# A change to a kernel

A Trainium2 kernel in Tile for eight cores. Each change is traced through the code before it is run; then its result is given, and at the end why.

## The inputs

From the reference program:

~~~python
kernel_name = 'mk_perceiver_d1_seqx_r2_476550'
~~~

The reference program's inputs, by name, type and shape, before any split over the cores:

~~~text
x: bfloat16 [1, 512, 512]
ctx_1024: bfloat16 [1, 8192, 512]
L0_xattn_in_proj_weight: bfloat16 [1536, 512]
L0_xattn_in_proj_bias: bfloat16 [1536]
L0_xattn_out_proj_weight: bfloat16 [512, 512]
L0_xattn_out_proj_bias: bfloat16 [512]
L0_attn_in_proj_weight: bfloat16 [1536, 512]
L0_attn_in_proj_bias: bfloat16 [1536]
L0_attn_out_proj_weight: bfloat16 [512, 512]
L0_attn_out_proj_bias: bfloat16 [512]
L0_ffn_W_gate: bfloat16 [512, 8]
L0_ffn_W_in: bfloat16 [8, 512, 2048]
L0_ffn_b_in: bfloat16 [8, 2048]
L0_ffn_W_out: bfloat16 [8, 2048, 512]
L0_ffn_b_out: bfloat16 [8, 512]
~~~

## The kernel

This version passes the check below.

~~~python
from concourse import mybir
import concourse.bass as bass
F32 = mybir.dt.float32
BF = mybir.dt.bfloat16
I32 = mybir.dt.int32
U32 = mybir.dt.uint32
AF = mybir.ActivationFunctionType
OP = mybir.AluOpType
AX = mybir.AxisListType
ET = mybir.EngineType
PSUM = bass.MemoryType.PSUM
GROUPS = [list(range(8))]
SCALE = 1.0 / float(32.0 ** 0.5)
EPS = 1e-5
BIG = 4096.0
def input_shard_spec():
    return {}
def kernel(tc, ins, outs):
    nc = tc.nc
    V, A, G, T, S = nc.vector, nc.scalar, nc.gpsimd, nc.tensor, nc.sync
    xw = ins["L0_xattn_in_proj_weight"]
    xbias = ins["L0_xattn_in_proj_bias"]
    ctx = ins["ctx_1024"][0]
    x_in = ins["x"][0]
    with (
        tc.tile_pool(name="cst", bufs=1) as cst,
        tc.tile_pool(name="wk", bufs=2) as wk,
        tc.tile_pool(name="ps", bufs=1, space=PSUM) as ps,
    ):
        def psS():
            return ps.tile([128, 3, 512], F32, tag="S", name="S", bufs=2)
        def psM():
            return ps.tile([128, 512], F32, tag="M", name="M", bufs=1)
        def psMb():
            return ps.tile([128, 8, 128], BF, tag="M", name="Mb", bufs=1)
        def psA():
            return ps.tile([128, 512], F32, tag="acc", name="acc", bufs=1)
        iotaJ = cst.tile([128, 128], F32, name="iotaJ")
        G.iota(iotaJ[:], [[1, 128]], base=0, channel_multiplier=0, allow_small_or_imprecise_dtypes=True)
        iotaP = cst.tile([128, 1], F32, name="iotaP")
        G.iota(iotaP[:], [[0, 1]], base=0, channel_multiplier=1, allow_small_or_imprecise_dtypes=True)
        mhalf = cst.tile([128, 1], F32, name="mhalf")
        G.memset(mhalf[:], -0.5)
        onesb = cst.tile([128, 128], BF, name="onesb")
        V.memset(onesb[:], 1.0)
        Vaug = cst.tile([128, 8, 16, 33], BF, name="Vaug")
        G.memset(Vaug[:, :, :, 32:33], 1.0)
        payA = cst.tile([128, 3, 528], BF, name="payA")
        pay3 = cst.tile([128, 532], BF, name="pay3")
        G.memset(pay3[:, 528:532], 0.0)
        pay = [payA[:, 0], payA[:, 1], payA[:, 2], pay3[:]]
        xs = cst.tile([128, 4, 512], BF, name="xs")
        WkT = cst.tile([128, 4, 512], BF, name="WkT")
        WqT = cst.tile([128, 4, 512], BF, name="WqT")
        WvT = cst.tile([128, 4, 512], BF, name="WvT")
        cT = cst.tile([128, 4, 1024], BF, name="cT")
        bqk = cst.tile([128, 2, 4], BF, name="bqk")
        bv_bc = cst.tile([128, 512], BF, name="bv_bc")
        with tc.manual_schedule(engines={ET.SP, ET.Activation}):
            S.dma_start_transpose(WkT[:, :, 0:128], xw[512:640, :])
            A.dma_start(out=xs[:, 0], in_=x_in[0:128, :])
            S.dma_start_transpose(WqT[:, :, 0:128], xw[0:128, :])
            A.dma_start(out=xs[:, 1], in_=x_in[128:256, :])
            pid_s = S.partition_id()
            S.dma_start_transpose(cT[:, :, 0:512], ctx[bass.ds(pid_s * 1024, 512), :])
            A.dma_start(out=bqk[:], in_=xbias[0:1024].rearrange("(s c p) -> p s c", p=128, s=2), allow_slow_non_contiguous=True)
            S.dma_start_transpose(cT[:, :, 512:1024], ctx[bass.ds(pid_s * 1024 + 512, 512), :])
            A.dma_start(out=xs[:, 2:4], in_=x_in[256:512, :].rearrange("(t p) e -> p t e", p=128))
            A.dma_start(out=bv_bc[:], in_=xbias[1024:1536].unsqueeze(0).to_broadcast([128, 512]))
            dmy = cst.tile([1, 1], F32, name="dmy")
            A.activation(dmy[:], onesb[0:1, 0:1], AF.Exp)
            S.dma_start_transpose(WvT[:], xw[1024:1536, :])
            S.dma_start_transpose(WkT[:, :, 128:512], xw[640:1024, :])
            S.dma_start_transpose(WqT[:, :, 128:512], xw[128:512, :])
            Wo2Tr = cst.tile([128, 4, 64], BF, name="Wo2Tr")
            S.dma_start_transpose(Wo2Tr[:], ins["L0_attn_out_proj_weight"][bass.ds(pid_s * 64, 64), :])
            xT = wk.tile([128, 4, 512], BF, name="xT", tag="bigB", bufs=1)
            S.dma_start_transpose(xT[:], x_in[:, :])
            WoT = cst.tile([128, 4, 512], BF, name="WoT")
            S.dma_start_transpose(WoT[:], ins["L0_xattn_out_proj_weight"][:, :])
            xs48 = cst.tile([48, 512], BF, name="xs48")
            for t in range(3):
                S.dma_start(out=xs48[16 * t:16 * t + 16, :], in_=x_in[bass.ds(pid_s * 16 + 128 * t, 16), :])
            Wv2 = cst.tile([128, 4, 512], BF, name="Wv2")
            aw = ins["L0_attn_in_proj_weight"].rearrange("(c j t d) e -> t j d c e", t=3, d=32, j=4)[2]
            ab = ins["L0_attn_in_proj_bias"].rearrange("(c j t d) -> t j d c", t=3, d=32, j=4)[2]
            bv2 = cst.tile([128, 4], BF, name="bv2")
            for j in range(4):
                S.dma_start(out=Wv2[32 * j:32 * j + 32, :], in_=aw[j])
            bo_col = cst.tile([128, 4], BF, name="bo_col")
            S.dma_start(out=bo_col[:], in_=ins["L0_xattn_out_proj_bias"].rearrange("(c p) -> p c", p=128), allow_slow_non_contiguous=True)
            Won = wk.tile([128, 4, 512], BF, name="Won", tag="bigA", bufs=1)
            S.dma_start(out=Won[:], in_=ins["L0_xattn_out_proj_weight"].rearrange("(c p) h -> p c h", p=128))
            for j in range(4):
                S.dma_start(out=bv2[32 * j:32 * j + 32, :], in_=ab[j], allow_slow_non_contiguous=True)
            Wo2n = wk.tile([128, 4, 512], BF, name="Wo2n", bufs=1)
            S.dma_start(out=Wo2n[:], in_=ins["L0_attn_out_proj_weight"].rearrange("(c p) v -> p c v", p=128))
            bo2_col = cst.tile([128, 4], BF, name="bo2_col")
            S.dma_start(out=bo2_col[:], in_=ins["L0_attn_out_proj_bias"].rearrange("(c p) -> p c", p=128), allow_slow_non_contiguous=True)
            bo2r = cst.tile([1, 64], BF, name="bo2r")
            S.dma_start(out=bo2r[:], in_=ins["L0_attn_out_proj_bias"][bass.ds(pid_s * 64, 64)].unsqueeze(0))
            bo_row = cst.tile([1, 512], BF, name="bo_row")
            S.dma_start(out=bo_row[:], in_=ins["L0_xattn_out_proj_bias"][:].unsqueeze(0))
            Wg = cst.tile([128, 4, 8], BF, name="Wg")
            S.dma_start(out=Wg[:], in_=ins["L0_ffn_W_gate"].rearrange("(c p) e -> p c e", p=128))
            rowb = cst.tile([1, 512], BF, name="rowb")
            S.dma_start(out=rowb[:], in_=ins["L0_ffn_b_out"][bass.ds(pid_s, 1), :])
            b_in = cst.tile([1, 2048], BF, name="b_in")
            S.dma_start(out=b_in[:], in_=ins["L0_ffn_b_in"][bass.ds(pid_s, 1), :])
            Win = cst.tile([128, 4, 2048], BF, name="Win")
            S.dma_start(out=Win[:], in_=ins["L0_ffn_W_in"][bass.ds(pid_s, 1)].rearrange("o (c p) m -> p (o c) m", p=128))
            Wout = cst.tile([128, 16, 512], BF, name="Wout")
            S.dma_start(out=Wout[:], in_=ins["L0_ffn_W_out"][bass.ds(pid_s, 1)].rearrange("o (m p) d -> p (o m) d", p=128))
        pid_v = V.partition_id()
        def rsqrt(var, n):
            v = wk.tile([128, n], F32, name="rs_v", tag=f"rs_v{n}")
            V.tensor_scalar(v[:], var, EPS, None, OP.add)
            yi = wk.tile([128, n], I32, name="rs_i", tag=f"rs_i{n}")
            V.tensor_scalar(yi[:], v[:].bitcast(I32), -0.5, float(0x5F3759DF), OP.mult, OP.add)
            y = yi[:].bitcast(F32)
            for _ in range(2):
                t = wk.tile([128, n], F32, name="rs_t", tag=f"rs_t{n}")
                if n == 1:
                    V.scalar_tensor_tensor(t[:], y, v[:], y, OP.mult, OP.mult)
                else:
                    V.tensor_tensor(t[:], y, y, OP.mult)
                    V.tensor_tensor(t[:], t[:], v[:], OP.mult)
                V.tensor_scalar(t[:], t[:], -0.5, 1.5, OP.mult, OP.add)
                y2 = wk.tile([128, n], F32, name="rs_y", tag=f"rs_y{n}", bufs=3)
                V.tensor_tensor(y2[:], y, t[:], OP.mult)
                y = y2[:]
            return y
        def layernorm(dst, src, pool=False):
            st = wk.tile([128, 6], F32, name="bn_s", bufs=4)
            V.bn_stats(st[:], src)
            mv = wk.tile([128, 2], F32, name="bn_m", bufs=4)
            V.bn_aggr(mv[:], st[:])
            if pool:
                ve = wk.tile([128, 1], F32, name="bn_e", bufs=4)
                V.tensor_scalar(ve[:], mv[:, 1:2], EPS, None, OP.add)
                rt = wk.tile([128, 1], F32, name="bn_r", bufs=4)
                G.tensor_tensor(rt[:], ve[:], mhalf[:], OP.pow)
                r = rt[:]
            else:
                r = rsqrt(mv[:, 1:2], 1)
            V.tensor_scalar(dst, src, mv[:, 0:1], r, OP.subtract, OP.mult)
        def transpose4(src, name, eng=None):
            pt = psMb()
            for c in range(4):
                T.transpose(pt[:, c], src[:, c * 128:(c + 1) * 128], ident[:])
            dst = wk.tile([128, 4, 128], BF, name=name)
            V.tensor_copy(dst[:], pt[:, 0:4])
            return dst
        xnT = cst.tile([128, 4, 512], BF, name="xnT")
        KT = cst.tile([128, 4, 1024], BF, name="KT")
        QT = cst.tile([128, 4, 512], BF, name="QT")
        xn = {}
        def ln_x(t):
            xn[t] = wk.tile([128, 512], BF, name="xn", bufs=4)
            layernorm(xn[t][:], xs[:, t], pool=True)
        def tr_x(t):
            pt = psMb()
            for c in range(4):
                T.transpose(pt[:, c], xn[t][:, c * 128:(c + 1) * 128], ident[:])
            V.tensor_copy(xnT[:, :, t * 128:(t + 1) * 128], pt[:, 0:4])
        def k_proj(g, n):
            m = psM()
            for c in range(4):
                T.matmul(m[:], lhsT=WkT[:, c, g * 128:(g + 1) * 128], rhs=cT[:, c, n * 512:(n + 1) * 512], start=(c == 0), stop=(c == 3))
            V.tensor_scalar(KT[:, g, n * 512:(n + 1) * 512], m[:], bqf[:, 1, g:g + 1], None, OP.add)
        def q_proj(g, q0, q1):
            m = psM()
            n = (q1 - q0) * 128
            for c in range(4):
                T.matmul(m[:, 0:n], lhsT=WqT[:, c, g * 128:(g + 1) * 128], rhs=xnT[:, c, q0 * 128:q1 * 128], start=(c == 0), stop=(c == 3))
            V.tensor_scalar(QT[:, g, q0 * 128:q1 * 128], m[:, 0:n], bqf[:, 0, g:g + 1], None, OP.add)
        last_pro = [None]
        def after(ins, prev, why):
            tc.add_manual_dep(ins.ins, prev.ins.name, mybir.DependencyInfo(mybir.DependencyClass.NoSync, mybir.DependencyReason.DATA), reason=why)
        def v_proj(g, n):
            m = psM()
            for k in range(4):
                kt = n * 4 + k
                for c in range(4):
                    mm = T.matmul(m[:, k * 128:(k + 1) * 128], lhsT=cT[:, c, kt * 128:(kt + 1) * 128], rhs=WvT[:, c, g * 128:(g + 1) * 128], start=(c == 0), stop=(c == 3))
            V.tensor_tensor(Vaug[:, n * 4:n * 4 + 4, 4 * g:4 * g + 4, 0:32], m[:].rearrange("p (k h d) -> p k h d", d=32, h=4),
                            bv_bc[:, g * 128:(g + 1) * 128].rearrange("p (h d) -> p h d", d=32).unsqueeze(1).to_broadcast([128, 4, 4, 32]), OP.add)
        banks = [(qb, g, hf, j) for g in range(4) for qb in (0, 1, 2) for hf in range(2) for j in range(4)]
        banks += [(qb, g, hf, j) for qb in (3,) for g in range(4) for hf in range(2) for j in range(4)]
        units = [banks[i:i + 3] for i in range(0, 128, 3)]
        accs = {}
        last_exp = [None]
        def emit_qk(u):
            s = psS()
            n = len(units[u])
            for kt in range(4):
                for b, (qb, g, hf, j) in enumerate(units[u]):
                    k0 = (hf * 4 + kt) * 128
                    T.matmul(s[:, b, kt * 128:(kt + 1) * 128], lhsT=KT[32 * j:32 * j + 32, g, k0:k0 + 128],
                             rhs=QT[32 * j:32 * j + 32, g, qb * 128:(qb + 1) * 128], start=True, stop=True)
            p = wk.tile([128, 3, 512], BF, name="P", bufs=4)
            last_exp[0] = A.activation(p[:, 0:n], s[:, 0:n], AF.Exp, scale=SCALE)
            return p
        def emit_av(p, b, bank):
            qb, g, hf, j = bank
            if hf == 0 and j == 0:
                accs[qb, g] = psA()
            ac = accs[qb, g]
            for kt in range(4):
                T.matmul(ac[:, j * 33:(j + 1) * 33], lhsT=p[:, b, kt * 128:(kt + 1) * 128], rhs=Vaug[:, hf * 4 + kt, 4 * g + j, :],
                         start=(hf == 0 and kt == 0), stop=(hf == 1 and kt == 3), skip_group_check=True)
            if hf == 1 and j == 3:
                av = ac[:, 0:132].rearrange("p (h d) -> p h d", d=33)
                ev = (lambda o, i: A.copy(o, i)) if (qb == 3 and g == 3) else (lambda o, i: V.tensor_copy(o, i))
                ev(pay[qb][:, g * 128:(g + 1) * 128].rearrange("p (h d) -> p h d", d=32), av[:, :, 0:32])
                ev(pay[qb][:, 512 + 4 * g:516 + 4 * g], av[:, :, 32])
                if g == 3 and qb == 2:
                    reduce_own()
                if g == 3 and qb == 3:
                    gather_partials(3)
                return True
            return False
        parts = {}
        def exchange(out, src, **pat):
            read = [src] if "reduce" in pat else []
            with tc.collective(replica_groups=GROUPS, shared_outs=[out], shared_ins=read, sems=1) as cc:
                (r,) = cc.sems
                n = cc.remote_dma_broadcast_einops(out, src, remote_sem=r, **pat)
                cc.wait_inc(r, n, acquire=[out], acquire_for_writing=read)
        own8 = []
        def reduce_own():
            own8.append(cst.tile([48, 528], BF, name="own8"))
            exchange(own8[0][:], payA[:], reduce="R (S a) t f -> S (t a) f", op=OP.add)
        def gather_partials(qb):
            every = wk.tile([128, 8, 532], BF, name="parts", tag="parts", bufs=3)
            exchange(every[:], pay3[:], repeat="R p f -> S p R f")
            parts[qb] = every
        payW = cst.tile([128, 6, 64], BF, name="payW")
        payB = cst.tile([128, 3, 64], BF, name="payB")
        base48 = cst.tile([48, 8, 64], BF, name="base48")
        WcTr = cst.tile([128, 4, 64], BF, name="WcTr")
        allW = cst.tile([128, 8, 6, 64], BF, name="allW")
        def center_v(c):
            if True:
                st = wk.tile([128, 6], F32, name="bn_s", bufs=4)
                V.bn_stats(st[:], Wv2[:, c])
                mv = wk.tile([128, 2], F32, name="bn_m", bufs=4)
                V.bn_aggr(mv[:], st[:])
                V.tensor_scalar(Wv2[:, c], Wv2[:, c], mv[:, 0:1], None, OP.subtract)
        def w_comb():
            m = psM()
            for ec in range(4):
                for c in range(4):
                    T.matmul(m[:, ec * 64:(ec + 1) * 64], lhsT=Wv2[:, c, ec * 128:(ec + 1) * 128], rhs=Wo2Tr[:, c, :], start=(c == 0), stop=(c == 3))
            for c in range(4):
                T.matmul(m[:, 256:320], lhsT=bv2[:, c:c + 1].to_broadcast([128, 128]), rhs=Wo2Tr[:, c, :], start=(c == 0), stop=False)
            T.matmul(m[:, 256:320], lhsT=onesb[0:1, :], rhs=bo2r[:], start=False, stop=True)
            V.tensor_copy(WcTr[:], m[:, 0:256].rearrange("p (c f) -> p c f", f=64))
            V.tensor_copy(payW[:, 5], m[:, 256:320])
        def g_comb():
            m = psM()
            for hc in range(4):
                for c in range(4):
                    T.matmul(m[:, hc * 64:(hc + 1) * 64], lhsT=Won[:, c, hc * 128:(hc + 1) * 128], rhs=WcTr[:, c, :], start=(c == 0), stop=(c == 3))
            for t in range(4):
                for c in range(4):
                    T.matmul(m[:, 256 + t * 64:256 + (t + 1) * 64], lhsT=xT[:, c, t * 128:(t + 1) * 128], rhs=WcTr[:, c, :], start=(c == 0), stop=False)
                for c in range(4):
                    T.matmul(m[:, 256 + t * 64:256 + (t + 1) * 64], lhsT=bo_col[:, c:c + 1].to_broadcast([128, 128]), rhs=WcTr[:, c, :], start=False, stop=(c == 3))
            V.tensor_copy(payW[:, 0:4], m[:, 0:256].rearrange("p (c f) -> p c f", f=64))
            V.tensor_copy(payB[:], m[:, 256:448].rearrange("p (c f) -> p c f", f=64))
            V.tensor_copy(payW[:, 4], m[:, 448:512])
            exchange(allW[:], payW[:], repeat="R p a f -> S p R a f")
            exchange(base48[:], payB[:], rearrange="R (S a) t f -> S (t a) R f")
        GX = cst.tile([128, 4, 32], BF, name="GX")
        TH = cst.tile([128, 4, 16], BF, name="TH")
        GO = cst.tile([128, 4, 32], BF, name="GO")
        lgx = cst.tile([128, 2, 2, 8], F32, name="lgx")
        x48T = cst.tile([128, 4, 48], BF, name="x48T")
        bcw = cst.tile([128, 8], F32, name="bcw")
        def hilo(dst, ps_ap, shape, name):
            f = wk.tile(shape, F32, name=name, bufs=1)
            V.tensor_copy(f[:], ps_ap[0])
            V.tensor_tensor(f[:], f[:], ps_ap[1], OP.add)
            V.tensor_copy(dst[0], f[:])
            V.tensor_tensor(dst[1], f[:], dst[0], OP.subtract)
        def gate1():
            m = psM()
            for c in range(4):
                T.matmul(m[:, 0:8], lhsT=onesb[:], rhs=Wg[:, c, :], start=(c == 0), stop=(c == 3))
            mean = wk.tile([128, 8], F32, name="wgm", bufs=1)
            V.tensor_scalar(mean[:], m[:, 0:8], 1.0 / 512, None, OP.mult)
            f = wk.tile([128, 4, 8], F32, name="wgf", bufs=1)
            V.tensor_tensor(f[:], Wg[:], mean[:].unsqueeze(1).to_broadcast([128, 4, 8]), OP.subtract)
            V.tensor_copy(GX[:, :, 0:8], f[:])
            V.tensor_tensor(GX[:, :, 8:16], f[:], GX[:, :, 0:8], OP.subtract)
        def gate2():
            m = psM()
            for vc in range(4):
                for c in range(4):
                    T.matmul(m[:, vc * 16:(vc + 1) * 16], lhsT=Wo2n[:, c, vc * 128:(vc + 1) * 128], rhs=GX[:, c, 0:16], start=(c == 0), stop=(c == 3))
            mv = m[:, 0:64].rearrange("p (v e) -> p v e", e=16)
            hilo((TH[:, :, 0:8], TH[:, :, 8:16]), (mv[:, :, 0:8], mv[:, :, 8:16]), [128, 4, 8], "thf")
        def gate3():
            m = psM()
            for ec in range(4):
                for c in range(4):
                    T.matmul(m[:, ec * 16:(ec + 1) * 16], lhsT=Wv2[:, c, ec * 128:(ec + 1) * 128], rhs=TH[:, c, :], start=(c == 0), stop=(c == 3))
            for c in range(4):
                T.matmul(m[:, 64:80], lhsT=bv2[:, c:c + 1].to_broadcast([128, 128]), rhs=TH[:, c, :], start=(c == 0), stop=False)
            for c in range(4):
                T.matmul(m[:, 64:80], lhsT=bo2_col[:, c:c + 1].to_broadcast([128, 128]), rhs=GX[:, c, 0:16], start=False, stop=(c == 3))
            mv = m[:, 0:64].rearrange("p (v e) -> p v e", e=16)
            hilo((GX[:, :, 16:24], GX[:, :, 24:32]), (mv[:, :, 0:8], mv[:, :, 8:16]), [128, 4, 8], "gxf")
            V.tensor_copy(bcw[:], m[:, 64:72])
            V.tensor_tensor(bcw[:], bcw[:], m[:, 72:80], OP.add)
        def gate4():
            m = psM()
            for hc in range(4):
                for c in range(4):
                    T.matmul(m[:, hc * 32:(hc + 1) * 32], lhsT=Won[:, c, hc * 128:(hc + 1) * 128], rhs=GX[:, c, :], start=(c == 0), stop=(c == 3))
            for t in range(2):
                n = 48 if t == 0 else 128
                for c in range(4):
                    T.matmul(m[0:n, 128 + t * 32:128 + (t + 1) * 32], lhsT=x48T[:, c, :] if t == 0 else xT[:, c, 384:512], rhs=GX[:, c, :], start=(c == 0), stop=False)
                for c in range(4):
                    T.matmul(m[0:n, 128 + t * 32:128 + (t + 1) * 32], lhsT=bo_col[:, c:c + 1].to_broadcast([128, n]), rhs=GX[:, c, :], start=False, stop=(c == 3))
            gv = m[:, 0:128].rearrange("p (h k i e) -> p h k i e", h=4, k=2, i=2)
            gd = GO[:].rearrange("p h (k i e) -> p h k i e", k=2, i=2)
            for k in range(2):
                hilo((gd[:, :, k, 0, :], gd[:, :, k, 1, :]), (gv[:, :, k, 0, :], gv[:, :, k, 1, :]), [128, 4, 8], f"gof{k}")
            for t in range(2):
                n = 48 if t == 0 else 128
                xv = m[0:n, 128 + t * 32:160 + t * 32].rearrange("p (k i e) -> p k i e", k=2, i=2)
                V.tensor_copy(lgx[0:n, t], xv[:, :, 0, :])
                V.tensor_tensor(lgx[0:n, t], lgx[0:n, t], xv[:, :, 1, :], OP.add)
                V.tensor_tensor(lgx[0:n, t, 0, :], lgx[0:n, t, 0, :], bcw[0:n], OP.add)
        def x48_tr():
            pt = psMb()
            for c in range(4):
                T.transpose(pt[:, c, 0:48], xs48[:, c * 128:(c + 1) * 128], ident[0:48, 0:48])
            V.tensor_copy(x48T[:], pt[:, 0:4, 0:48])
        payX = cst.tile([48, 780], F32, name="payX")
        allX = cst.tile([128, 3, 780], F32, name="allX")
        x2_3 = cst.tile([128, 512], F32, name="x2_3")
        x2n_3 = cst.tile([128, 512], BF, name="x2n_3")
        mask_3 = cst.tile([128, 8], BF, name="mask_3")
        comb_3 = cst.tile([128, 8], F32, name="comb_3")
        x2 = [allX[:, t, 0:512] for t in range(3)] + [x2_3[:]]
        x2n = [allX[:, t, 512:768].bitcast(BF) for t in range(3)] + [x2n_3[:]]
        mask = [allX[:, t, 768:772].bitcast(BF) for t in range(3)] + [mask_3[:]]
        comb = [allX[:, t, 772:780] for t in range(3)] + [comb_3[:]]
        posm = cst.tile([128, 4, 8], F32, name="posm")
        sel = cst.tile([128, 4, 128], BF, name="sel")
        def rs(var):
            n = var.shape[0]
            ve = wk.tile([n, 1], F32, name=f"bn_e{n}", bufs=4)
            V.tensor_scalar(ve[:], var, EPS, None, OP.add)
            rt = wk.tile([n, 1], F32, name=f"bn_r{n}", bufs=4)
            G.tensor_tensor(rt[:], ve[:], mhalf[0:n], OP.pow)
            return rt[:]
        def stats(src):
            n = src.shape[0]
            st = wk.tile([n, 6], F32, name=f"bn_s{n}", bufs=4)
            V.bn_stats(st[:], src)
            mv = wk.tile([n, 2], F32, name=f"bn_m{n}", bufs=4)
            V.bn_aggr(mv[:], st[:])
            return mv
        def x1_mm(xps, n, oT, res):
            T.matmul(xps, lhsT=onesb[0:1, 0:n], rhs=bo_row[:], start=True, stop=False)
            T.matmul(xps, lhsT=ident[0:n, 0:n], rhs=res, start=False, stop=False)
            for c in range(4):
                T.matmul(xps, lhsT=oT[:, c, :], rhs=WoT[:, c, :], start=False, stop=(c == 3))
        def u_mm(m, n, oT, base):
            T.matmul(m, lhsT=ident[0:n, 0:n], rhs=base, start=True, stop=False)
            for c in range(4):
                T.matmul(m, lhsT=oT[:, c, :], rhs=allW[:, :, c, :], start=False, stop=(c == 3))
        def g_mm(g, n, oT):
            for c in range(4):
                T.matmul(g[0:n, 0:32], lhsT=oT[:, c, :], rhs=GO[:, c, :], start=(c == 0), stop=(c == 3))
        def mk_x1b(x1b, xps, n):
            V.tensor_tensor(x1b.rearrange("p (r f) -> p r f", f=64), xps.rearrange("p (r f) -> p r f", f=64), allW[0:n, :, 5, :], OP.add)
        def logits(g, n, lx, r1, mdst):
            gv = g[0:n, 0:32].rearrange("p (k i e) -> p k i e", k=2, i=2)
            ab = wk.tile([n, 2, 8], F32, name=f"ab{n}", bufs=1)
            V.tensor_tensor(ab[:], gv[:, :, 0, :], lx, OP.add)
            V.tensor_tensor(ab[:], ab[:], gv[:, :, 1, :], OP.add)
            lg = wk.tile([n, 8], F32, name=f"lg{n}", bufs=1)
            V.scalar_tensor_tensor(lg[:], ab[:, 1, :], r1, ab[:, 0, :], OP.mult, OP.add)
            mx = wk.tile([n, 8], F32, name=f"mx{n}", bufs=1)
            V.max(mx[:], lg[:])
            V.tensor_scalar(mdst, lg[:], mx[:, 1:2], None, OP.is_ge)
            return lg, mx
        def weights(lg, mx, r2, msk, cdst, n):
            sm = wk.tile([n, 1], F32, name=f"sm{n}", bufs=1)
            V.tensor_tensor(sm[:], mx[:, 0:1], mx[:, 1:2], OP.add)
            ar = wk.tile([n, 8], F32, name=f"ar{n}", bufs=1)
            V.tensor_scalar(ar[:], lg[:], 2.0, sm[:], OP.mult, OP.subtract)
            V.tensor_scalar(ar[:], ar[:], r2, 0.5, OP.mult, OP.mult)
            th = wk.tile([n, 8], F32, name=f"th{n}", bufs=1)
            A.activation(th[:], ar[:], AF.Tanh)
            V.tensor_scalar(th[:], th[:], 0.5, 0.5, OP.mult, OP.add)
            V.tensor_tensor(cdst, th[:], msk, OP.mult)
        def positions(qbs):
            p = psA()
            off = wk.tile([128, len(qbs), 8], F32, name=f"off{len(qbs)}", bufs=1)
            for i, qb in enumerate(qbs):
                second = qb % 2 == 1
                T.matmul(p[:, i * 8:i * 8 + 8], lhsT=tri[:], rhs=mask[qb], start=True, stop=not second)
                if second:
                    T.matmul(p[:, i * 8:i * 8 + 8], lhsT=onesb[:], rhs=mask[qb - 1], start=False, stop=True)
                V.tensor_scalar(off[:, i], mask[qb], -BIG, BIG, OP.mult, OP.add)
            V.tensor_tensor(posm[:, qbs[0]:qbs[0] + len(qbs)], p[:, 0:8 * len(qbs)].rearrange("p (i e) -> p i e", e=8), off[:], OP.add)
            for qb in qbs:
                V.tensor_scalar(sel[:, qb], iotaJ[:], posm[:, qb, bass.ds(pid_v, 1)], None, OP.is_equal)
        def chain_own():
            n = 48
            ov = own8[0]
            rl = wk.tile([48, 16], F32, name="rl48", bufs=1)
            V.reciprocal(rl[:], ov[:, 512:528])
            on = wk.tile([48, 512], BF, name="on", bufs=1)
            V.tensor_tensor(on[:].rearrange("p (h d) -> p h d", d=32), ov[:, 0:512].rearrange("p (h d) -> p h d", d=32), rl[:].unsqueeze(2).to_broadcast([48, 16, 32]), OP.mult)
            yield 3
            pt = psMb()
            for c in range(4):
                T.transpose(pt[:, c, 0:48], on[:, c * 128:(c + 1) * 128], ident[0:48, 0:48])
            oT = wk.tile([128, 4, 48], BF, name="oT48", bufs=1)
            V.tensor_copy(oT[:], pt[:, 0:4, 0:48])
            yield 1
            m = psM()
            xps = m[0:48, :]
            x1_mm(xps, 48, oT, xs48[:])
            mv = stats(xps)
            r1 = rs(mv[:, 1:2])
            x1b = wk.tile([48, 512], F32, name="x1b48", tag="x1b", bufs=1)
            mk_x1b(x1b[:], xps, 48)
            yield 1
            m = psM()
            u_mm(m[0:48, :], 48, oT, base48[:])
            x2o = payX[:, 0:512]
            V.scalar_tensor_tensor(x2o, m[0:48, :], r1, x1b[:], OP.mult, OP.add)
            mv2 = stats(x2o)
            yield 1
            g = psM()
            g_mm(g, 48, oT)
            r2 = rs(mv2[:, 1:2])
            mo = payX[:, 768:772].bitcast(BF)
            lg, mx = logits(g, 48, lgx[0:48, 0], r1, mo)
            V.tensor_scalar(payX[:, 512:768].bitcast(BF), x2o, mv2[:, 0:1], r2, OP.subtract, OP.mult)
            weights(lg, mx, r2, mo, payX[:, 772:780], 48)
            exchange(allX[:], payX[:], repeat="R (t a) f -> S (R a) t f", sizes={"t": 3})
        def chain3():
            qb = 3
            pt = parts[qb]
            ls = wk.tile([128, 16], F32, name="ls", bufs=1)
            V.tensor_reduce(ls[:], pt[:, :, 512:528].rearrange("p r h -> p h r"), AX.X, OP.add)
            rl = wk.tile([128, 16], F32, name="rl", bufs=1)
            V.reciprocal(rl[:], ls[:])
            rh = wk.tile([128, 512], BF, name="rh", bufs=1)
            V.tensor_copy(rh[:].rearrange("p (h d) -> p h d", d=32), rl[:].unsqueeze(2).to_broadcast([128, 16, 32]))
            big = psS()
            lps, sps, xps = big[:, 0], big[:, 1], big[:, 2]
            for c in range(4):
                for r in range(8):
                    T.matmul(sps[:, c * 128:(c + 1) * 128], lhsT=pt[:, r, c * 128:(c + 1) * 128], rhs=ident[:], start=(r == 0), stop=(r == 7))
                if c == 1:
                    for cc in range(4):
                        T.matmul(lps[:, cc * 128:(cc + 1) * 128], lhsT=rh[:, cc * 128:(cc + 1) * 128], rhs=ident[:], start=True, stop=True)
            lb = wk.tile([128, 512], F32, name="lb", tag="lb", bufs=1)
            A.copy(lb[:], lps)
            oT = wk.tile([128, 4, 128], BF, name="oT", bufs=1)
            V.tensor_tensor(oT[:].rearrange("p c q -> p (c q)"), sps, lb[:], OP.mult)
            yield "o"
            x1_mm(xps, 128, oT, xs[:, qb])
            mv = stats(xps)
            r1 = rs(mv[:, 1:2])
            m = psM()
            u_mm(m[:], 128, oT, allW[:, :, 4, :])
            g = psA()
            g_mm(g, 128, oT)
            x1b = wk.tile([128, 512], F32, name="x1b", tag="x1b", bufs=1)
            mk_x1b(x1b[:], xps, 128)
            yield "u"
            lg, mx = logits(g, 128, lgx[:, 1], r1, mask[qb])
            V.scalar_tensor_tensor(x2[qb], m[:], r1, x1b[:], OP.mult, OP.add)
            mv2 = stats(x2[qb])
            r2 = rs(mv2[:, 1:2])
            positions([3])
            V.tensor_scalar(x2n[qb], x2[qb], mv2[:, 0:1], r2, OP.subtract, OP.mult)
            yield "n"
            weights(lg, mx, r2, mask[qb], comb[qb], 128)
        yall = {}
        yps = {}
        def moe(sb):
            qa = 2 * sb
            big = psS()
            for i in range(2):
                for k in range(4):
                    mt = i * 4 + k
                    T.matmul(big[:, i, k * 128:(k + 1) * 128], lhsT=b_in[0:1, mt * 128:(mt + 1) * 128], rhs=onesb[0:1, :], start=(k == 0), stop=False, skip_group_check=True)
            T.matmul(big[:, 2], lhsT=onesb[0:1, :], rhs=rowb[:], start=True, stop=False)
            yield "bias"
            m = psM() if sb == 1 else psA()
            for c in range(4):
                for t in range(2):
                    T.matmul(m[:, c * 128:(c + 1) * 128], lhsT=x2n[qa + t][:, c * 128:(c + 1) * 128], rhs=sel[:, qa + t], start=(t == 0), stop=(t == 1))
            xg = wk.tile([128, 4, 128], BF, name="xg")
            A.copy(xg[:, 0:2], m[:, 0:256].rearrange("p (c j) -> p c j", c=2))
            V.tensor_copy(xg[:, 2:4], m[:, 256:512].rearrange("p (c j) -> p c j", c=2))
            yield "gather"
            h = wk.tile([128, 16, 128], BF, name="h", tag="bigB", bufs=1)
            def win(g):
                i = g % 2
                for k in range(4):
                    mt = g * 4 + k
                    if g >= 2:
                        T.matmul(big[:, i, k * 128:(k + 1) * 128], lhsT=b_in[0:1, mt * 128:(mt + 1) * 128], rhs=onesb[0:1, :], start=(k == 0), stop=False, skip_group_check=True)
                    for c in range(4):
                        T.matmul(big[:, i, k * 128:(k + 1) * 128], lhsT=Win[:, c, mt * 128:(mt + 1) * 128], rhs=xg[:, c, :], start=False, stop=(c == 3), skip_group_check=True)
                A.activation(h[:, g * 4:g * 4 + 4].rearrange("p k j -> p (k j)"), big[:, i], AF.Gelu)
            def wout(g):
                for k in range(4):
                    mt = g * 4 + k
                    T.matmul(big[:, 2], lhsT=h[:, mt, :], rhs=Wout[:, mt, :], start=False, stop=(mt == 15))
            win(0)
            yield "w0"
            win(1)
            yield "w1"
            wout(0)
            yield "o0"
            win(2)
            yield "w2"
            wout(1)
            yield "o1"
            win(3)
            yield "w3"
            wout(2)
            wout(3)
            yp = wk.tile([128, 512], BF, name="yp")
            A.copy(yp[:, 0:256], big[:, 2, 0:256])
            V.tensor_copy(yp[:, 256:512], big[:, 2, 256:512])
            yps[sb] = yp
        def moe_send(sb):
            every = wk.tile([128, 8, 512], BF, name="yall", tag="parts", bufs=3)
            exchange(every[:], yps[sb][:], repeat="R p f -> S p R f")
            yall[sb] = every
        selT = {}
        def sel_sw(qb):
            sw = wk.tile([128, 8, 128], BF, name="sw", bufs=2)
            for e in range(8):
                V.tensor_scalar(sw[:, e], iotaJ[:], posm[:, qb, e:e + 1], comb[qb][:, e:e + 1], OP.is_equal, OP.mult)
            return sw
        def sel_tr(qb, sw, pt):
            for e in range(8):
                T.transpose(pt[:, e], sw[:, e], ident[:])
            st = wk.tile([128, 8, 128], BF, name="st")
            A.copy(st[:, 0:4], pt[:, 0:4])
            V.tensor_copy(st[:, 4:8], pt[:, 4:8])
            selT[qb] = st
        def final(qb, m):
            for e in range(8):
                T.matmul(m, lhsT=selT[qb][:, e, :], rhs=yall[qb // 2][:, e, :], start=(e == 0), stop=(e == 7))
            r = wk.tile([128, 512], BF, name="res")
            V.tensor_tensor(r[:], m, x2[qb], OP.add)
            S.dma_start(out=outs[0][0][qb * 128:(qb + 1) * 128, :], in_=r[:])
        nu = len(units)
        fill = {}
        def at(step, fn, *args):
            while step in fill and len(fill[step]) >= 1:
                step += 1
            fill.setdefault(step, []).append((fn, args))
        def many(*fns):
            for f in fns:
                f()
        def tr_23():
            tr_x(2)
            tr_x(3)
        at(0, v_proj, 0, 0)
        at(1, v_proj, 0, 1)
        at(2, tr_x, 2)
        at(3, tr_x, 3)
        at(4, q_proj, 0, 2, 4)
        for g in (1, 2, 3):
            b0 = 8 * g - 3 if g < 3 else 20
            at(b0, k_proj, g, 0)
            at(b0 + 1, q_proj, g, 0, 4)
            at(b0 + 2, k_proj, g, 1)
            at(b0 + 3, v_proj, g, 0)
            at(b0 + 4, v_proj, g, 1)
        at(18, x48_tr)
        at(19, many, w_comb, gate1)
        at(26, g_comb)
        at(28, gate2)
        at(30, gate3)
        at(32, gate4)
        chains = [[38, 0, chain_own(), False]]
        def step_chain(c, u):
            try:
                r = next(c[2])
                c[0] = u + r
            except StopIteration:
                c[2] = None
        bqf = cst.tile([128, 2, 4], F32, name="bqf")
        bo_f = cst.tile([128, 4], F32, name="bo_f")
        ident = cst.tile([128, 128], BF, name="ident")
        tri = cst.tile([128, 128], BF, name="tri")
        with tc.manual_schedule(engines={ET.PE, ET.DVE, ET.Activation, ET.Pool}):
            if True:
                V.tensor_scalar(ident[:], iotaJ[:], iotaP[:], None, OP.is_equal)
                V.tensor_scalar(tri[:], iotaJ[:], iotaP[:], None, OP.is_gt)
                wrm = psA()
                for i in range(40):
                    T.matmul(wrm[:, 0:128], lhsT=onesb[:], rhs=onesb[:], start=True, stop=True)
                rr = []
                for t in range(4):
                    xn[t] = wk.tile([128, 512], BF, name="xn", bufs=4)
                def ln_stats(t):
                    st = wk.tile([128, 6], F32, name="bn_s", bufs=4)
                    V.bn_stats(st[:], xs[:, t])
                    mv = wk.tile([128, 2], F32, name="bn_m", bufs=4)
                    V.bn_aggr(mv[:], st[:])
                    ve = wk.tile([128, 1], F32, name="bn_e", bufs=4)
                    V.tensor_scalar(ve[:], mv[:, 1:2], EPS, None, OP.add)
                    rt = wk.tile([128, 1], F32, name="bn_r", bufs=4)
                    G.tensor_tensor(rt[:], ve[:], mhalf[:], OP.pow)
                    rr.append((mv, rt))
                def ln_app(t):
                    V.tensor_scalar(xn[t][:], xs[:, t], rr[t][0][:, 0:1], rr[t][1][:], OP.subtract, OP.mult)
                ln_stats(0)
                ln_stats(1)
                V.tensor_copy(bqf[:], bqk[:])
                ln_app(0)
                ln_app(1)
                for t in range(2):
                    pt = ps.tile([128, 8, 128], BF, tag="M" if t == 0 else "acc", name="Mb", bufs=1)
                    for c in range(4):
                        T.transpose(pt[:, c], xn[t][:, c * 128:(c + 1) * 128], ident[:])
                    V.tensor_copy(xnT[:, :, t * 128:(t + 1) * 128], pt[:, 0:4])
                ln_stats(2)
                s0 = psS()
                for c in range(4):
                    T.matmul(s0[:, 0, 0:256], lhsT=WqT[:, c, 0:128], rhs=xnT[:, c, 0:256], start=(c == 0), stop=(c == 3))
                V.tensor_scalar(QT[:, 0, 0:256], s0[:, 0, 0:256], bqf[:, 0, 0:1], None, OP.add)
                ln_stats(3)
                for n in range(2):
                    for c in range(4):
                        last_pro[0] = T.matmul(s0[:, 1 + n], lhsT=WkT[:, c, 0:128], rhs=cT[:, c, n * 512:(n + 1) * 512], start=(c == 0), stop=(c == 3))
                    if n == 0:
                        A.activation(KT[:, 0, 0:256], s0[:, 1, 0:256], AF.Identity, bias=bqf[:, 1, 0:1])
                        V.tensor_scalar(KT[:, 0, 256:512], s0[:, 1, 256:512], bqf[:, 1, 0:1], None, OP.add)
                        ptile0 = emit_qk(0)
                        ln_app(2)
                        ln_app(3)
                    else:
                        V.tensor_scalar(KT[:, 0, 512:1024], s0[:, 2], bqf[:, 1, 0:1], None, OP.add)
            if True:
                ptile = {0: ptile0}
                for u in range(nu + 2):
                    if u == 9:
                        pass
                    if 9 <= u < 13:
                        center_v(u - 9)
                    if 0 < u < nu:
                        ptile[u] = emit_qk(u)
                    rest = []
                    if u >= 2:
                        todo = list(enumerate(units[u - 2]))
                        while todo:
                            b, bank = todo.pop(0)
                            if emit_av(ptile[u - 2], b, bank):
                                break
                        rest = todo
                    for fn, args in fill.get(u, []):
                        fn(*args)
                    due = [c for c in chains if c[2] is not None and u >= c[0]]
                    due = [c for c in due if c[3]] or due
                    if due and u not in fill:
                        step_chain(due[0], u)
                    for b, bank in rest:
                        emit_av(ptile[u - 2], b, bank)
            while chains[0][2] is not None:
                step_chain(chains[0], 0)
            m0, m1, c3 = moe(0), moe(1), chain3()
            def go(gen, n=1):
                for _ in range(n):
                    next(gen, None)
            positions([0, 1, 2])
            go(m0, 6)
            go(c3)
            go(m0)
            go(c3)
            go(m0, 20)
            go(m1)
            go(c3)
            moe_send(0)
            go(m1)
            go(m1)
            go(c3)
            sw0 = sel_sw(0)
            pt = ps.tile([128, 8, 128], BF, tag="acc", name="Mb", bufs=1)
            go(m1)
            sel_tr(0, sw0, pt)
            go(m1)
            sw1 = sel_sw(1)
            go(m1)
            pt = ps.tile([128, 8, 128], BF, tag="M", name="Mb", bufs=1)
            sel_tr(1, sw1, pt)
            go(m1, 20)
            moe_send(1)
            sw2 = sel_sw(2)
            sw3 = sel_sw(3)
            final(0, psA()[:])
            final(1, psM()[:])
            pt = ps.tile([128, 8, 128], BF, tag="acc", name="Mb", bufs=1)
            sel_tr(2, sw2, pt)
            pt = ps.tile([128, 8, 128], BF, tag="M", name="Mb", bufs=1)
            sel_tr(3, sw3, pt)
            final(2, psA()[:])
            final(3, psM()[:])
~~~

## The check

Each version is built for the chip and then run in the instruction-level simulator with its race detector on. The run must end, and the outputs must be finite and agree with the reference within bounds. A version can fail by a data race, a semaphore race, a deadlock, NaN or inf, wrong values, a read of memory that it has not written, or a refusal by the build. The simulator fills memory that was never written with NaN and refuses most reads of bytes that still belong to an earlier tile. Tile gives a tile its slot at its first write; tiles of one tag take their slots in the order in which the code first writes them, while other ready work may be reordered; a deadlock over slots is found when the kernel is built.

## Change 1, to the kernel above

~~~diff
--- before.py
+++ after.py
@@ -167,12 +167,16 @@
             m = psM()
             for c in range(4):
                 T.matmul(m[:], lhsT=WkT[:, c, g * 128:(g + 1) * 128], rhs=cT[:, c, n * 512:(n + 1) * 512], start=(c == 0), stop=(c == 3))
+                if c < 3:
+                    yield
             V.tensor_scalar(KT[:, g, n * 512:(n + 1) * 512], m[:], bqf[:, 1, g:g + 1], None, OP.add)
         def q_proj(g, q0, q1):
             m = psM()
             n = (q1 - q0) * 128
             for c in range(4):
                 T.matmul(m[:, 0:n], lhsT=WqT[:, c, g * 128:(g + 1) * 128], rhs=xnT[:, c, q0 * 128:q1 * 128], start=(c == 0), stop=(c == 3))
+                if c < 3:
+                    yield
             V.tensor_scalar(QT[:, g, q0 * 128:q1 * 128], m[:, 0:n], bqf[:, 0, g:g + 1], None, OP.add)
         last_pro = [None]
         def after(ins, prev, why):
@@ -183,6 +187,8 @@
                 kt = n * 4 + k
                 for c in range(4):
                     mm = T.matmul(m[:, k * 128:(k + 1) * 128], lhsT=cT[:, c, kt * 128:(kt + 1) * 128], rhs=WvT[:, c, g * 128:(g + 1) * 128], start=(c == 0), stop=(c == 3))
+                if k < 3:
+                    yield
             V.tensor_tensor(Vaug[:, n * 4:n * 4 + 4, 4 * g:4 * g + 4, 0:32], m[:].rearrange("p (k h d) -> p k h d", d=32, h=4),
                             bv_bc[:, g * 128:(g + 1) * 128].rearrange("p (h d) -> p h d", d=32).unsqueeze(1).to_broadcast([128, 4, 4, 32]), OP.add)
         banks = [(qb, g, hf, j) for g in range(4) for qb in (0, 1, 2) for hf in range(2) for j in range(4)]
@@ -208,7 +214,7 @@
             ac = accs[qb, g]
             for kt in range(4):
                 T.matmul(ac[:, j * 33:(j + 1) * 33], lhsT=p[:, b, kt * 128:(kt + 1) * 128], rhs=Vaug[:, hf * 4 + kt, 4 * g + j, :],
-                         start=(hf == 0 and kt == 0), stop=(hf == 1 and kt == 3), skip_group_check=True)
+                         start=(hf == 0 and j == 0 and kt == 0), stop=(hf == 1 and j == 3 and kt == 3), skip_group_check=True)
             if hf == 1 and j == 3:
                 av = ac[:, 0:132].rearrange("p (h d) -> p h d", d=33)
                 ev = (lambda o, i: A.copy(o, i)) if (qb == 3 and g == 3) else (lambda o, i: V.tensor_copy(o, i))
@@ -278,10 +284,9 @@
         lgx = cst.tile([128, 2, 2, 8], F32, name="lgx")
         x48T = cst.tile([128, 4, 48], BF, name="x48T")
         bcw = cst.tile([128, 8], F32, name="bcw")
-        def hilo(dst, ps_ap, shape, name):
+        def hilo(dst, both, shape, name):
             f = wk.tile(shape, F32, name=name, bufs=1)
-            V.tensor_copy(f[:], ps_ap[0])
-            V.tensor_tensor(f[:], f[:], ps_ap[1], OP.add)
+            V.tensor_reduce(f[:], both, AX.X, OP.add)
             V.tensor_copy(dst[0], f[:])
             V.tensor_tensor(dst[1], f[:], dst[0], OP.subtract)
         def gate1():
@@ -299,8 +304,7 @@
             for vc in range(4):
                 for c in range(4):
                     T.matmul(m[:, vc * 16:(vc + 1) * 16], lhsT=Wo2n[:, c, vc * 128:(vc + 1) * 128], rhs=GX[:, c, 0:16], start=(c == 0), stop=(c == 3))
-            mv = m[:, 0:64].rearrange("p (v e) -> p v e", e=16)
-            hilo((TH[:, :, 0:8], TH[:, :, 8:16]), (mv[:, :, 0:8], mv[:, :, 8:16]), [128, 4, 8], "thf")
+            hilo((TH[:, :, 0:8], TH[:, :, 8:16]), m[:, 0:64].rearrange("p (v i e) -> p v e i", e=8, i=2), [128, 4, 8], "thf")
         def gate3():
             m = psM()
             for ec in range(4):
@@ -310,10 +314,8 @@
                 T.matmul(m[:, 64:80], lhsT=bv2[:, c:c + 1].to_broadcast([128, 128]), rhs=TH[:, c, :], start=(c == 0), stop=False)
             for c in range(4):
                 T.matmul(m[:, 64:80], lhsT=bo2_col[:, c:c + 1].to_broadcast([128, 128]), rhs=GX[:, c, 0:16], start=False, stop=(c == 3))
-            mv = m[:, 0:64].rearrange("p (v e) -> p v e", e=16)
-            hilo((GX[:, :, 16:24], GX[:, :, 24:32]), (mv[:, :, 0:8], mv[:, :, 8:16]), [128, 4, 8], "gxf")
-            V.tensor_copy(bcw[:], m[:, 64:72])
-            V.tensor_tensor(bcw[:], bcw[:], m[:, 72:80], OP.add)
+            hilo((GX[:, :, 16:24], GX[:, :, 24:32]), m[:, 0:64].rearrange("p (v i e) -> p v e i", e=8, i=2), [128, 4, 8], "gxf")
+            V.tensor_reduce(bcw[:], m[:, 64:80].rearrange("p (i e) -> p e i", i=2), AX.X, OP.add)
         def gate4():
             m = psM()
             for hc in range(4):
@@ -325,15 +327,11 @@
                     T.matmul(m[0:n, 128 + t * 32:128 + (t + 1) * 32], lhsT=x48T[:, c, :] if t == 0 else xT[:, c, 384:512], rhs=GX[:, c, :], start=(c == 0), stop=False)
                 for c in range(4):
                     T.matmul(m[0:n, 128 + t * 32:128 + (t + 1) * 32], lhsT=bo_col[:, c:c + 1].to_broadcast([128, n]), rhs=GX[:, c, :], start=False, stop=(c == 3))
-            gv = m[:, 0:128].rearrange("p (h k i e) -> p h k i e", h=4, k=2, i=2)
-            gd = GO[:].rearrange("p h (k i e) -> p h k i e", k=2, i=2)
-            for k in range(2):
-                hilo((gd[:, :, k, 0, :], gd[:, :, k, 1, :]), (gv[:, :, k, 0, :], gv[:, :, k, 1, :]), [128, 4, 8], f"gof{k}")
+            gd = GO[:].rearrange("p h (k i e) -> p (h k) i e", k=2, i=2)
+            hilo((gd[:, :, 0, :], gd[:, :, 1, :]), m[:, 0:128].rearrange("p (h i e) -> p h e i", i=2, e=8), [128, 8, 8], "gof")
             for t in range(2):
                 n = 48 if t == 0 else 128
-                xv = m[0:n, 128 + t * 32:160 + t * 32].rearrange("p (k i e) -> p k i e", k=2, i=2)
-                V.tensor_copy(lgx[0:n, t], xv[:, :, 0, :])
-                V.tensor_tensor(lgx[0:n, t], lgx[0:n, t], xv[:, :, 1, :], OP.add)
+                V.tensor_reduce(lgx[0:n, t], m[0:n, 128 + t * 32:160 + t * 32].rearrange("p (k i e) -> p k e i", k=2, i=2), AX.X, OP.add)
                 V.tensor_tensor(lgx[0:n, t, 0, :], lgx[0:n, t, 0, :], bcw[0:n], OP.add)
         def x48_tr():
             pt = psMb()
@@ -381,10 +379,9 @@
         def mk_x1b(x1b, xps, n):
             V.tensor_tensor(x1b.rearrange("p (r f) -> p r f", f=64), xps.rearrange("p (r f) -> p r f", f=64), allW[0:n, :, 5, :], OP.add)
         def logits(g, n, lx, r1, mdst):
-            gv = g[0:n, 0:32].rearrange("p (k i e) -> p k i e", k=2, i=2)
             ab = wk.tile([n, 2, 8], F32, name=f"ab{n}", bufs=1)
-            V.tensor_tensor(ab[:], gv[:, :, 0, :], lx, OP.add)
-            V.tensor_tensor(ab[:], ab[:], gv[:, :, 1, :], OP.add)
+            V.tensor_reduce(ab[:], g[0:n, 0:32].rearrange("p (k i e) -> p k e i", k=2, i=2), AX.X, OP.add)
+            V.tensor_tensor(ab[:], ab[:], lx, OP.add)
             lg = wk.tile([n, 8], F32, name=f"lg{n}", bufs=1)
             V.scalar_tensor_tensor(lg[:], ab[:, 1, :], r1, ab[:, 0, :], OP.mult, OP.add)
             mx = wk.tile([n, 8], F32, name=f"mx{n}", bufs=1)
@@ -420,7 +417,7 @@
             V.reciprocal(rl[:], ov[:, 512:528])
             on = wk.tile([48, 512], BF, name="on", bufs=1)
             V.tensor_tensor(on[:].rearrange("p (h d) -> p h d", d=32), ov[:, 0:512].rearrange("p (h d) -> p h d", d=32), rl[:].unsqueeze(2).to_broadcast([48, 16, 32]), OP.mult)
-            yield 3
+            yield 1
             pt = psMb()
             for c in range(4):
                 T.transpose(pt[:, c, 0:48], on[:, c * 128:(c + 1) * 128], ident[0:48, 0:48])
@@ -564,36 +561,34 @@
             V.tensor_tensor(r[:], m, x2[qb], OP.add)
             S.dma_start(out=outs[0][0][qb * 128:(qb + 1) * 128, :], in_=r[:])
         nu = len(units)
-        fill = {}
-        def at(step, fn, *args):
-            while step in fill and len(fill[step]) >= 1:
-                step += 1
-            fill.setdefault(step, []).append((fn, args))
-        def many(*fns):
+        bg = []
+        def once(*fns):
             for f in fns:
                 f()
-        def tr_23():
-            tr_x(2)
-            tr_x(3)
-        at(0, v_proj, 0, 0)
-        at(1, v_proj, 0, 1)
-        at(2, tr_x, 2)
-        at(3, tr_x, 3)
-        at(4, q_proj, 0, 2, 4)
+            yield from ()
+        def whole(gen):
+            for _ in gen:
+                pass
+            yield from ()
+        bg.append((0, whole(v_proj(0, 0))))
+        bg.append((1, whole(v_proj(0, 1))))
+        bg.append((2, once(lambda: tr_x(2))))
+        bg.append((3, once(lambda: tr_x(3))))
+        bg.append((4, whole(q_proj(0, 2, 4))))
         for g in (1, 2, 3):
-            b0 = 8 * g - 3 if g < 3 else 20
-            at(b0, k_proj, g, 0)
-            at(b0 + 1, q_proj, g, 0, 4)
-            at(b0 + 2, k_proj, g, 1)
-            at(b0 + 3, v_proj, g, 0)
-            at(b0 + 4, v_proj, g, 1)
-        at(18, x48_tr)
-        at(19, many, w_comb, gate1)
-        at(26, g_comb)
-        at(28, gate2)
-        at(30, gate3)
-        at(32, gate4)
-        chains = [[38, 0, chain_own(), False]]
+            bg += [(5, k_proj(g, 0)), (5, k_proj(g, 1)), (5, q_proj(g, 0, 4)), (5, v_proj(g, 0)), (5, v_proj(g, 1))]
+        bg.append((22, once(x48_tr)))
+        bg.append((24, once(w_comb)))
+        bg.append((25, once(gate1)))
+        bg.append((26, once(g_comb)))
+        bg.append((28, once(gate2)))
+        bg.append((34, once(gate3)))
+        bg.append((35, once(gate4)))
+        warm = [None]
+        def keep_warm(m, n):
+            for _ in range(n):
+                T.matmul(m, lhsT=onesb[:], rhs=WkT[:, 0, 0:m.shape[1]], start=False, stop=True, skip_group_check=True)
+        chains = [[37, 0, chain_own(), False]]
         def step_chain(c, u):
             try:
                 r = next(c[2])
@@ -656,10 +651,6 @@
             if True:
                 ptile = {0: ptile0}
                 for u in range(nu + 2):
-                    if u == 9:
-                        pass
-                    if 9 <= u < 13:
-                        center_v(u - 9)
                     if 0 < u < nu:
                         ptile[u] = emit_qk(u)
                     rest = []
@@ -670,14 +661,26 @@
                             if emit_av(ptile[u - 2], b, bank):
                                 break
                         rest = todo
-                    for fn, args in fill.get(u, []):
-                        fn(*args)
-                    due = [c for c in chains if c[2] is not None and u >= c[0]]
-                    due = [c for c in due if c[3]] or due
-                    if due and u not in fill:
-                        step_chain(due[0], u)
+                    left = 1 if u < 5 else 4 if u < 8 else 3
+                    did = 0
+                    while left and bg and bg[0][0] <= u:
+                        try:
+                            next(bg[0][1])
+                            left -= 1
+                            did += 1
+                        except StopIteration:
+                            bg.pop(0)
+                            did += 1
+                            left -= 1
+                    if not bg and chains[0][2] is not None and u >= chains[0][0]:
+                        step_chain(chains[0], u)
                     for b, bank in rest:
                         emit_av(ptile[u - 2], b, bank)
+                    if u >= 2 and did < 2 and u < nu:
+                        last = units[u - 2][-1]
+                        keep_warm(accs[last[0], last[1]][:, 256:512], 3)
+                    if u in (15, 17, 19, 21):
+                        center_v((u - 15) // 2)
             while chains[0][2] is not None:
                 step_chain(chains[0], 0)
             m0, m1, c3 = moe(0), moe(1), chain3()
~~~

### Trace

1. The hunks, in order.
   - `k_proj`, `q_proj` and `v_proj` become generators of four pieces that hold one `M` tile across yields.
   - `emit_av` sets `start` once per `acc` tile instead of once per head.
   - `hilo`, `gate2`, `gate3` and `gate4` replace a copy and an add by a `tensor_reduce` over a permuted PSUM view, and `logits` replaces one of its two adds by such a `tensor_reduce`. Tags `gof0` and `gof1` become `gof`.
   - `chain_own` yields 1 instead of 3 after its first part.
   - `fill` and `at` give way to the list `bg`. `keep_warm` is new and writes `acc` columns 256:512. The chain starts at 37.
   - The loop drives `bg` with a budget, and `center_v` moves to u = 15, 17, 19, 21.

2. Unit numbers. `banks` holds 24 entries per g for qb 0 to 2, so g=1 begins at bank 24, which is unit 8. g=2 begins at unit 16, g=3 at unit 24, and qb=3 at bank 96, unit 32. `nu` is 43. At step u the order is `emit_qk(u)`, then `emit_av` of unit u-2, then `bg`.

3. Is every K, Q and V written before its first reader?
   - Steps 0 to 4 have budget 1. A `whole` or `once` item runs fully inside one `next` and raises StopIteration, which pops it and spends the unit. So `v_proj(0,0)`, `v_proj(0,1)`, `tr_x(2)`, `tr_x(3)` and `q_proj(0,2,4)` take one step each.
   - Unit 0's `emit_av` is at step 2, after both V halves. qb=2 first appears at bank 16, unit 5, after step 4.
   - Each generator costs four `next` calls, the fourth doing the last piece and the evacuation. Steps 5, 6 and 7 with budget 4 finish `k_proj(1,0)`, `k_proj(1,1)` and `q_proj(1,0,4)`. `emit_qk(8)` comes next, with nothing to spare.

4. V for g=1 is the tight one. Step 8 gives three pieces of `v_proj(1,0)`. Step 9 gives its last piece and two of `v_proj(1,1)`. Step 10 runs `emit_av` of unit 8 first: banks 24, 25, 26, all hf=0, which read `Vaug` kt 0 to 3, written at step 9. Step 10's `bg` then finishes `v_proj(1,1)` and starts `k_proj(2,0)`. The first hf=1 bank is 28, in unit 9, used at step 11. The order holds.

5. The later groups. From step 10 the pieces available are 1 + 3n.
   - K and Q of g=2 need 12: done at step 14, needed at 16. V of g=2 needs 20: done at step 17, first needed at 18.
   - K and Q of g=3 need 32: done at step 21, needed at 24. All 40 are done at step 23, and V is needed at 26.
   - Step 24 then runs `x48_tr` and `w_comb`, 25 `gate1`, 26 `g_comb`, 28 `gate2`, 34 `gate3`, 35 `gate4`. The last `center_v` is at step 21, before `w_comb` reads `Wv2`. `GX`, `TH`, `WcTr` and `x48T` each have their writer earlier.

6. Can a second `M` tile be wanted while a generator holds one? `M` has one slot. Only `bg[0]` advances, and the chain runs under `if not bg`. `emit_qk` uses `S`, `emit_av` and `keep_warm` use `acc`, and `center_v` uses no PSUM. No second `M` tile opens in between, so no slot cycle arises.

7. The `start` flag. Under the Trainium skill's PSUM page, a first matmul clears the written-bits of the whole 2 KiB bank on the quadrants it writes, and a later matmul without it overwrites where the bit is clear. The j=0, hf=0, kt=0 matmul writes 128 partitions, so it clears all four quadrants. Then j=1 at kt=0 finds columns 33:66 clear and overwrites; kt=1 to 3 add; hf=1 adds again. This is the page's idiom with disjoint columns.
   The earlier flag cleared the bits of j=0 to 2 before hf=1 came, so those heads kept only their second half in both numerator and denominator. The new sums cover all keys, which moves the result toward the reference.
   Does the simulator clear by bank? The unchanged `moe` uses `start=(k == 0)` over four column blocks, on a bank reused at `g >= 2`, which is right only with that rule.

8. `keep_warm` writes `accs[...][:, 256:512]` with `start=False`. The tile's j=0 matmul has run by then, since `rest` is emitted first, so its bits began clear: the first warm matmul overwrites and later ones add finite sums. The evacuation reads only `ac[:, 0:132]`.
   Shapes: `onesb` [128,128] and `WkT[:, 0, 0:256]` into 256 columns, within one bank. At u=2 the read waits for the `WkT[:, :, 128:512]` transpose, on a queue that waits for no compute.
   If the unit's last bank is hf=1, j=3 (unit 7, bank 23), the warm write follows the V copy out of the same bank. It is the same tile, so Tile orders the two engines. The next `psA()` is first written later, so no released slot is touched.

9. The reductions. In `gate2` columns are v*16 + i*8 + e, and `"p (v i e) -> p v e i"` gives [128,4,8,2], reduced over i into fp32 [128,4,8]. In `gate4` columns are h*32 + k*16 + i*8 + e, which is (hk)*16 + i*8 + e, so h counts eight rows. `GO` merges h (step 32) with k (step 16, count 2) into one step of 16. `bcw`, `lgx` and `ab` have matching shapes. Each has one PSUM input on VectorE and an fp32 output, so nothing is low precision. `logits` adds `lx` from SBUF afterwards, in place, elementwise. `gof` takes 256 bytes in place of two times 128.

10. The chain. `reduce_own` fires at bank 95, unit 31, step 33. The chain runs at steps 37, 38, 39, 40 and 41, so `own8[0]` exists and `lgx` comes from step 35. Its last `exchange` now precedes `gather_partials(3)` at step 44; before, it followed. Every core runs the same order, and neither exchange reads what the other writes. The engines may stall for `own8`, but its senders depend on nothing later. Where the wait inside `exchange` executes is not printed; no cycle shows. The names `fill`, `at` and `many` have no users left.

11. Weighing. No fault was found. The riskiest new accesses are the single `start` per `acc` bank with `keep_warm` in the same bank; they are closed by `start=(hf == 0 and j == 0 and kt == 0)` on a 128-partition output. The tightest order is `q_proj(1,0,4)` finishing at step 7, closed by `4 if u < 8`. A remaining doubt is the moved exchange. The forecast is a pass.

Verdict before the run: it passes the check (chance of passing: 83 in 100).

### Result

The version passed the check.

## Why change 1 passed

A near version read memory that it had not written, or went out of bounds:

~~~text
concourse.bass_interp.WorkerFailure: Worker process crashed during simulation: 1 (exit code 1), 2 (exit code 1), 3 (exit code 1), 4 (exit code 1), 5 (exit code 1), 6 (exit code 1), 7 (exit code 1), 8 (exit code 1)
Worker 1 raised RuntimeError: Attempt to read data for sbuf tensor QT_188 (id: 40) accessed memory that's uninitialized
(The other workers' errors are in this exception's `raised`, and on stderr.)
~~~

From that version to this one:

~~~diff
--- before.py
+++ after.py
@@ -566,9 +566,9 @@
             for f in fns:
                 f()
-            yield
+            yield from ()
         def whole(gen):
             for _ in gen:
                 pass
-            yield
+            yield from ()
         bg.append((0, whole(v_proj(0, 0))))
         bg.append((1, whole(v_proj(0, 1))))
~~~

The easiest place to break was the budget `left = 1 if u < 5`. Five items must be emitted in steps 0 to 4, one per step, before `emit_qk(5)`. Unit 5 holds banks 15, 16 and 17. Bank 16 is the first with qb=2, and it reads `QT[..., 0, 256:384]`, written only by `q_proj(0, 2, 4)`.

`yield from ()` yields nothing, so one `next` runs a `whole` or `once` item and pops it, at a cost of one. The fifth item therefore lands at step 4.

In the near version a bare `yield` makes each item cost two: one `next` to run it, one to pop it. Recounted, `v_proj(0, 0)` runs at step 0, `v_proj(0, 1)` at 2 and `tr_x(2)` at 4. Step 5 first emits `emit_qk(5)`. Only afterwards, with budget 4, does it pop, run `tr_x(3)`, pop and run `q_proj(0, 2, 4)`. The read precedes its writer in the code, so no dependency can hold it back. The message names tensor `QT_188` as uninitialized. It gives no instruction. In the code's order, the reads of banks 16 and 17 at step 5 are the first reads of `QT` bytes that have no earlier writer; unit 8's read of `QT[:, 1]` at step 8 would be the next, from the same doubled cost.

The rule comes from the code: emission order must put the writer first.

The trace in hindsight. The forecast was right. Step 3 decided it, with the one-unit cost of each item and unit 5 after step 4.

Step 8 is false in its example, "(unit 7, bank 23)". That unit's turn is step 9, where three pieces run, so `did < 2` fails and `keep_warm` is skipped. A warm write after the evacuation occurs for units 23, 31 and 39 (banks 71, 95, 119), at steps 25, 33 and 41. The closing argument, same tile and ordered by Tile, holds for those.

Step 10 rested on where the wait executes, which is not printed. The tools' source closes that: `wait_inc` executes nothing by default and itself holds no engine; later users of the acquired buffers wait. Its phrase "its senders" is wrong for `own8`: a broadcast with `reduce` is a read, in which each core pulls its slice from every core's `payA`. That source is complete at step 33, so the conclusion stands. The result settles the moved exchange in the simulator. For the `acc` start flag it shows only that the outputs stay within the bounds, since the version before passed with the other flag; step 7 rests on the written-bit rule. On the chip, neither was run.

To carry over. When fixed step slots are replaced by a budgeted list of generators, count how many `next` calls each item costs, including the one that only raises StopIteration. Then check that each writer is emitted before the first step whose code reads its bytes.
